# A change to a kernel

A Trainium2 kernel in Tile for eight cores. Each change is traced through the code before it is run; then its result is given, and at the end why.

## The inputs

From the reference program:

~~~python
kernel_name = 'mk_adaln_d1_jaxref_r8_361d2b'
~~~

The reference program's inputs, by name, type and shape, before any split over the cores:

~~~text
L0_attn_x: bfloat16 [2, 1024, 256]
L0_attn_wq: bfloat16 [256, 2048]
L0_attn_bq: bfloat16 [2048]
L0_attn_wkv: bfloat16 [256, 1024]
L0_attn_bkv: bfloat16 [1024]
L0_attn_wo: bfloat16 [2048, 256]
L0_ffn_gate_w: bfloat16 [8, 256]
L0_ffn_expert_w: bfloat16 [8, 256, 256]
L0_ffn_expert_b: bfloat16 [8, 256]
L0_c: bfloat16 [2, 256]
L0_wmod: bfloat16 [256, 1536]
~~~

## The kernel

This version passes the check below. Parts that the changes do not touch are left out, as marked.

~~~python
import ml_dtypes
import numpy as np
import concourse.bass as bass
from concourse import mybir
BF = mybir.dt.bfloat16
F32 = mybir.dt.float32
ALU = mybir.AluOpType
ACT = mybir.ActivationFunctionType
T = 1024
E = 256
D = 128
NH = 4
SCALE = float(1.0 / np.sqrt(128.0))
EPS = 1e-5
RL_MIN = 1e-30
RL_MAX = 1e30
# ... lines 17 to 47 left out
def kernel(tc, ins, outs):
# ... lines 49 to 58 left out
    with (
        tc.sbuf_pool(name="const", bufs=1) as cp,
        tc.sbuf_pool(name="work", bufs=2) as wp,
        tc.sbuf_pool(name="pp", bufs=14) as pp,
        tc.psum_pool(name="psS", bufs=3) as psS,
        tc.psum_pool(name="psO", bufs=1) as psO,
        tc.psum_pool(name="psM", bufs=2) as psM,
    ):
        V, S, P, G = nc.vector, nc.scalar, nc.tensor, nc.gpsimd
        x_sb = cp.tile([128, 8, E], BF, name="x_sb")
        x_res = cp.tile([128, 8, E], BF, name="x_res")
# ... lines 70 to 76 left out
        wo_sb = cp.tile([128, NH, E], BF, name="wo_sb")
        gw_sb = cp.tile([8, E], BF, name="gw_sb")
        eb_sb = cp.tile([8, E], BF, name="eb_sb")
        sel = cp.tile([128, 5, 128], BF, name="sel")
        ident = cp.tile([128, 128], BF, name="ident")
        ones_bf = cp.tile([128, 128], BF, name="ones_bf")
        eps_t = cp.tile([128, 1], F32, name="eps_t")
# ... lines 84 to 86 left out
        modT = cp.tile([128, 16, 4], F32, name="modT")
# ... lines 88 to 95 left out
        bT = cp.tile([128, 8], F32, name="bT")
        KT = cp.tile([128, T], BF, name="KT")
        QT = cp.tile([128, NH, T], BF, name="QT")
        rla = cp.tile([128, 8, NH], F32, name="rla")
        Va = cp.tile([128, 8, 130], BF, name="Va")
        wo_ga = cp.tile([128, NH, E], BF, name="wo_ga")
        gaR = cp.tile([128, E], BF, name="gaR")
# ... lines 103 to 120 stand in the diff
        fin_s = [cp.tile([128, 8, E], BF, name=f"fin_s{p}") for p in range(2)]
        mine_s = [cp.tile([128, E], BF, name=f"mine_s{p}") for p in range(2)]
        xb = x[0, :, :].rearrange("(n p) e -> p n e", p=128)
        wmod_r = wmod[:, :].rearrange("(k p) n -> p k n", p=128)
        with tc.collective(
            replica_groups=[list(range(8))],
            shared_outs=[WeT[:]] + [t[:] for t in rcv + fin + rcv_s + fin_s],
            sems=13,
        ) as cc, tc.manual_schedule():
            def all_gather(dst, src, sem):
                inc = cc.remote_dma_broadcast_einops(dst, src, remote_sem=sem, repeat="R p f -> S p R f")
                cc.wait_inc(sem, inc, acquire=[dst])
            def all_to_all(dst, src, sem):
                inc = cc.remote_dma_broadcast_einops(dst, src, remote_sem=sem, rearrange="R (S i) f -> S (R i) f")
# ... lines 135 to 149 left out
            nc.sync.dma_start(out=sel[:], in_=sel_d[:])
            nc.sync.dma_start(out=ew_sb[:], in_=ew[0, :, :].rearrange("(k p) d -> p k d", p=128))
            nc.sync.dma_start(out=wmod_sb[:, :, 768:1536], in_=wmod_r[:, :, 768:1536])
            for n in range(8):
                nc.sync.dma_start(
                    out=x_res[:, n, :], in_=x[0, n * 128 : (n + 1) * 128, :].rearrange("(i s) e -> s i e", s=8)
                )
            G.memset(ones_bf[:], 1.0)
            G.memset(eps_t[:], EPS)
            G.affine_select(
                out=ident[:], in_=ones_bf[:], pattern=[[1, 128]], compare_op=ALU.is_equal, fill=0.0, base=0,
                channel_multiplier=-1,
            )
            nc.gpsimd.dma_start(out=b6[0:4, :], in_=bq[:].rearrange("(h p) -> h p", p=128))
            nc.gpsimd.dma_start(out=b6[4:6, :], in_=bkv[:].rearrange("(o p) -> o p", o=2))
            G.memset(Va[:, :, 128:130], 1.0)
            nc.gpsimd.dma_start(out=gw_sb[:], in_=gate_w[:, :])
            nc.gpsimd.dma_start(out=eb_sb[:], in_=eb[:, :])
            G.memset(sbz[:], 0.0)
# ... lines 169 to 174 stand in the diff
                for _ in range(n):
                    P.matmul(pw[:], lhsT=warm[:, 0:128], rhs=warm[:], start=True, stop=True)
            def mod_matmuls(lo, hi, pool=psM, tag="m"):
                psm = pool.tile([128, 512], F32, tag=tag, name="ps_mod")
                for ch in range(lo, hi):
                    for k in range(2):
# ... lines 181 to 191 left out
            def mod_finish(lo, hi, v, hi_t):
                V.tensor_tensor(modT[:, lo:hi, 0:3], hi_t[:, 0 : hi - lo, 0:3], v[:, :, 3:6], ALU.add)
            reps = {}
            def rep_of(name, src, own=False):
                reps[name] = []
                for k in range(2):
                    t = cp.tile([128, 128], BF, name=f"rep_{name}{k}")
                    if own:
                        G.tensor_copy(t[:], src[:, k, 0:1].broadcast_to([128, 128]))
                    else:
                        G.tensor_copy(
                            t[:].rearrange("p (b m) -> p b m", b=2),
                            src[:, k, 1:3].unsqueeze(2).broadcast_to([128, 2, 64]),
                        )
                    reps[name].append(t)
            def row_of(name):
                psr = psM.tile([128, 512], F32, tag="m", name="ps_row")
                for k in range(2):
                    P.matmul(
                        psr[:, k * 128 : (k + 1) * 128], lhsT=reps[name][k][:], rhs=ident[:], start=True, stop=True
                    )
                return psr[:, 0:E]
            def stats(ns):
                sts = []
                for n in ns:
                    st = wp.tile([128, 6], F32, tag="st", bufs=4, name="st")
# ... lines 218 to 221 left out
            def rstd_of(dst, var):
                t1 = wp.tile([128, 8], F32, tag="lnv", name="lnv")
# ... lines 224 to 231 left out
            def ln_transposes(n, w, pool=psM, tags=("m", "m")):
# ... lines 233 to 236 left out
                for k in range(2):
                    P.transpose(pst[k][:, c : c + 128], xn[:, n, k * 128 : (k + 1) * 128], ident[:])
            def hT_evac(cs, both=False):
                V.tensor_scalar(hT[0][:, cs], pst[0][:], ca1[:, 0:1], modT[:, 0, 0:1], ALU.mult, ALU.add)
                if both:
                    V.tensor_scalar(hT[1][:, cs], pst[1][:], ca1[:, 1:2], modT[:, 1, 0:1], ALU.mult, ALU.add)
                else:
                    S.activation(hT[1][:, cs], pst[1][:], ACT.Identity, bias=modT[:, 1, 0:1], scale=ca1[:, 1:2])
            def proj(cs, w, dst, bias, eng, pool, tag):
                n = cs.stop - cs.start
                ps = pool.tile([128, 512], F32, tag=tag, name="ps_qk")
                for k in range(2):
                    P.matmul(
                        ps[:, 0:n], lhsT=w[:, k, :], rhs=hT[k][:, cs], start=(k == 0), stop=(k == 1 and eng != "act")
                    )
                if eng == "dve":
                    V.scalar_tensor_tensor(dst, ps[:, 0:n], bias, peT[:, cs], ALU.add, ALU.add)
                elif eng == "act":
                    P.matmul(ps[:, 0:n], lhsT=ident[:], rhs=peT[:, cs], start=False, stop=True)
                    S.activation(dst, ps[:, 0:n], ACT.Identity, bias=bias)
                else:
                    t = wp.tile([128, 512], BF, tag="qb", bufs=3, name="qb")
                    S.activation(t[:], ps[:], ACT.Identity, bias=bias)
                    V.tensor_tensor(dst, t[:], peT[:, cs], ALU.add)
            def k_proj(cs, eng, pool=psM, tag="m"):
                proj(cs, wkv_sb[:, :, 0:128], KT[:, cs], bT[:, 4:5], eng, pool, tag)
            def q_proj(cs, h, eng, pool=psS, tag="S"):
                proj(cs, wq_sb[:, :, h * 128 : (h + 1) * 128], QT[:, h, cs], bT[:, h : h + 1], eng, pool, tag)
            def v_proj(n0, n1, eng, pool=psM, tag="m"):
# ... lines 266 to 269 left out
                            psv[:, n - n0, :], lhsT=hT[k][:, n * 128 : (n + 1) * 128], rhs=wkv_sb[:, k, 128:256],
                            start=(k == 0), stop=(k == 1),
                        )
                if eng == "dve":
                    V.tensor_copy(Va[:, n0:n1, 0:128], psv[:])
                else:
# ... lines 276 to 281 stand in the diff
                    pss[:], lhsT=KT[:, kb * 128 : (kb + 1) * 128], rhs=QT[:, :, qt * 128 : (qt + 1) * 128],
                    start=True, stop=True,
                )
                pt = pp.tile([128, 512], BF, tag="P", name="pt")
                S.activation(pt[:], pss[:], ACT.Exp, scale=SCALE)
                if kb == qt:
                    dv = pt[:].rearrange("p (h q) -> p h q", h=NH)
                    G.affine_select(
                        out=dv, in_=dv, pattern=[[0, NH], [1, 128]], compare_op=ALU.is_ge, fill=0.0, base=0,
                        channel_multiplier=-1,
                    )
                pts[(qt, kb)] = pt
            def pv_unit(qt, kb, first, last):
                if first:
                    acc_o[0] = psO.tile([128, 512], F32, tag="oA", name="ps_oA")
# ... lines 297 to 312 stand in the diff
                    rl = rla[:, qt, 2 * i : 2 * i + 2]
                    V.reciprocal(rl, ov[:, :, 128])
                    rls.append(rl)
# ... lines 316 to 322 stand in the diff
                        V.tensor_tensor(
                            t[:], ovs[i][:, :, 0:128], rls[i].unsqueeze(2).broadcast_to([128, 2, 128]), ALU.mult
# ... lines 325 to 353 stand in the diff
                        psp[:, 0:E], lhsT=aT[h // 2][:, h % 2, :], rhs=wo_ga[:, h, :],
# ... lines 355 to 362 stand in the diff
                ps1 = psM.tile([128, 512], F32, tag="m", name="ps_x1")
                for t in range(4):
                    P.matmul(ps1[:, 0:E], lhsT=sel[:, t, :], rhs=src[t], start=(t == 0), stop=(t == 3))
                yield
                st = wp.tile([128, 6], F32, tag="st", bufs=4, name="st2")
                V.bn_stats(st[:], ps1[:, 0:E])
                mv2 = wp.tile([128, 2], F32, tag="mv2", name="mv2")
                V.bn_aggr(mv2[:], st[:])
                yield
                rs2 = wp.tile([128, 1], F32, tag="rs2", name="rs2")
                rstd_of(rs2[:], mv2[:, 1:2])
                xc = wp.tile([128, E], F32, tag="xc", name="xc")
                V.scalar_tensor_tensor(xc[:], ps1[:, 0:E], mv2[:, 0:1], cbR[:], ALU.subtract, ALU.mult)
                yield
                x1 = wp.tile([128, E], F32, tag="x1", name="x1")
                S.copy(x1[:], ps1[:, 0:E])
                h2 = wp.tile([128, E], BF, tag="h2", name="h2")
                V.scalar_tensor_tensor(h2[:], xc[:], rs2[:], sbR[:], ALU.mult, ALU.add)
                yield
                h2T = []
                if mode == WOVEN:
                    pst2 = psM.tile([128, 2, 128], BF, tag="m", name="ps_h2")
                    for k in range(2):
                        P.transpose(pst2[:, k, :], h2[:, k * 128 : (k + 1) * 128], ident[:])
                    t = wp.tile([128, 2, 128], BF, tag="h2Tw", name="h2Tw")
                    V.tensor_copy(t[:], pst2[:])
                    h2T = [t[:, 0, :], t[:, 1, :]]
                else:
                    for k in range(2):
                        pst2 = psM.tile([128, 128], BF, tag="m", name="ps_h2")
                        P.transpose(pst2[:], h2[:, k * 128 : (k + 1) * 128], ident[:])
                        t = wp.tile([128, 128], BF, tag=f"h2T{k}", name=f"h2T{k}")
                        if k == 0:
                            V.tensor_copy(t[:], pst2[:])
                        else:
                            S.copy(t[:], pst2[:])
                        h2T.append(t[:])
                yield
                psg = psM.tile([128, 512], F32, tag="m", name="ps_g")
                for k in range(2):
                    P.matmul(psg[:, 0:8], lhsT=h2T[k], rhs=gwT[:, k, :], start=(k == 0), stop=(k == 1))
                def y_mm(j):
                    if mode == WOVEN and j % 2 == 0:
                        psy = psO.tile([128, 512], F32, tag="acc", name="ps_y")
                    elif mode == WOVEN:
                        psy = psM.tile([128, 512], F32, tag="m", name="ps_y")
                    else:
                        psy = psS.tile([128, 512], F32, tag="S", name="ps_y")
# ... lines 411 to 416 left out
                psy = {}
                psy[0] = y_mm(0)
                yield
                lg_t = wp.tile([128, 8], F32, tag="lg", name="lg")
                V.tensor_copy(lg_t[:], psg[:, 0:8])
                lg = lg_t[:]
                mx = wp.tile([128, 8], F32, tag="mx", name="mx")
                V.max(mx[:], lg)
                nm = wp.tile([128, 1], F32, tag="nm", name="nm")
                V.tensor_scalar(nm[:], mx[:, 0:1], -1.0, None, ALU.mult)
                ee = wp.tile([128, 8], F32, tag="ee", name="ee")
                S.activation(ee[:], lg, ACT.Exp, bias=nm[:])
                yield
                ww = wp.tile([128, 8], F32, tag="ww", name="ww")
                sm = wp.tile([128, 1], F32, tag="sm", name="sm")
                V.scalar_tensor_tensor(ww[:], lg, mx[:, 1:2], ee[:], ALU.is_ge, ALU.mult, accum_out=sm[:])
                wb = wp.tile([128, 8], BF, tag="wb", name="wb")
                (V if mode == WOVEN else G).tensor_copy(wb[:], ww[:])
                psw = psM.tile([128, 128], BF, tag="m", name="ps_w")
                wT = wp.tile([8, 128], BF, tag="wT", name="wT")
                t1 = wp.tile([128, E], F32, tag="t1", name="t1")
                acc = wp.tile([128, E], F32, tag="acc", name="acc")
                def y_add(j):
                    for i in range(2):
                        e = 2 * j + i
                        y = psy[j][:, i * E : (i + 1) * E]
                        if e == 0:
                            V.tensor_scalar(acc[:], y, ww[:, 0:1], None, ALU.mult)
                        else:
                            V.scalar_tensor_tensor(acc[:], y, ww[:, e : e + 1], acc[:], ALU.mult, ALU.add)
                y_add(0)
                yield
                P.transpose(psw[0:8, :], wb[:], ident[:])
                V.tensor_copy(wT[:], psw[0:8, :])
                psy[1] = y_mm(1)
                y_add(1)
                yield
                psy[2] = y_mm(2)
                y_add(2)
                yield
                if mode == WOVEN:
                    psy[3] = psS.tile([128, 512], F32, tag="S", name="ps_y")
                    for k in range(2):
                        P.matmul(
                            psy[3][:], lhsT=h2T[k], rhs=WeT[:, 6:8, k, :], start=(k == 0), stop=(k == 1)
                        )
# ... lines 463 to 481 stand in the diff
                all_gather(fin[p][:], mine[p][:], sems[0])
            def sb_products():
                pss = psO.tile([128, 512], F32, tag="acc", name="ps_sbw")
                P.matmul(
                    pss[0:16, 0:E], lhsT=eb2[:].rearrange("p e b -> p (e b)"), rhs=eb_sb[:], start=True, stop=False
                )
                for n in range(16):
                    e, k = n // 2, n % 2
                    P.matmul(
                        pss[0:16, 0:E], lhsT=sbz[:, k, 16 * e : 16 * e + 16], rhs=WeT[:, e, k, :],
                        start=False, stop=(n == 15),
                    )
                    if n < 15:
# ... lines 495 to 569 stand in the diff
                wb = cp.tile([128, 8, 2], BF, name="wb2")
                G.tensor_tensor(
                    wb[:], ww[:].unsqueeze(2).broadcast_to([128, 8, 2]),
                    bstd[:].unsqueeze(1).broadcast_to([128, 8, 2]), ALU.mult,
                )
                psw = psM.tile([128, 128], BF, tag="m", name="ps_w")
                P.transpose(psw[0:16, :], wb[:].rearrange("p e b -> p (e b)"), ident[:])
                ys = cp.tile([128, 8, E], BF, name="ys")
                tmp = cp.tile([128, E], F32, name="ytmp")
# ... lines 579 to 603 stand in the diff
                    all_gather(fin[1][rows, :, :], mine[1][rows, :], sems[q])
                for q in range(4):
                    rows = slice(q * 32, q * 32 + 32)
                    t0 = 512 + (q % 2) * 256
                    ov = out[q // 2, t0 : t0 + 256, :].rearrange("(m r) e -> m (r e)", r=8)
                    (nc.sync, nc.scalar)[q % 2].dma_start(out=ov, in_=fin[1][rows, :, :].rearrange("p r e -> p (r e)"))
            def store(p, fin, eng):
                ov = out[:, p * 512 : (p + 1) * 512, :].rearrange("b (m r) e -> b m (r e)", r=8)
                eng.dma_start(out=ov, in_=fin[p][:].rearrange("p r e -> p (r e)"))
            def slow_path():
                pay_s = cp.tile([128, 8 * E], BF, name="pay_s")
                maskw = cp.tile([128, 2 * T], F32, name="maskw")
                G.memset(maskw[:], 3.0e38)
                G.affine_select(
                    out=maskw[:], in_=maskw[:], pattern=[[-1, 2 * T]], compare_op=ALU.is_ge, fill=-3.0e38,
                    base=T - 128, channel_multiplier=1,
                )
                with tc.For_i(0, 8, 1) as qt:
                    aTs = [wp.tile([128, 128], BF, tag=f"aTs{h}", name="aTs") for h in range(NH)]
                    for h in range(NH):
                        sm_t = wp.tile([128, T], F32, tag="sm_t", name="sm_t")
                        for i in range(2):
                            pss = psS.tile([128, 512], F32, tag="S", name="ps_ss")
                            P.matmul(
                                pss[:], lhsT=QT[:, h, bass.ds(qt * 128, 128)], rhs=KT[:, i * 512 : (i + 1) * 512],
                                start=True, stop=True,
                            )
                            V.scalar_tensor_tensor(
                                sm_t[:, i * 512 : (i + 1) * 512], pss[:], SCALE,
                                maskw[:, bass.ds((7 - qt) * 128 + i * 512, 512)], ALU.mult, ALU.min,
# ... lines 634 to 636 left out
                        pb = wp.tile([128, T], BF, tag="pb", name="pb")
                        ls = wp.tile([128, 1], F32, tag="ls", name="ls")
                        S.activation(pb[:], sm_t[:], ACT.Exp, bias=nmx[:], accum_out=ls[:])
                        psp_t = psM.tile([128, 8, 128], BF, tag="m", name="ps_pt")
                        for kb in range(8):
                            P.transpose(psp_t[:, kb, :], pb[:, kb * 128 : (kb + 1) * 128], ident[:])
# ... lines 643 to 655 left out
                    psp = psM.tile([128, 512], F32, tag="m", name="ps_ps")
# ... lines 657 to 664 left out
                for p in range(2):
                    src = [rcv_s[p][:, t * E : (t + 1) * E] for t in range(4)]
                    for _ in moe(p, SLOW, src, mine_s, fin_s, cc.sems[9 + p : 10 + p]):
# ... lines 668 to 677 left out
            lnv0 = wp.tile([128, 8], F32, tag="lnv", name="lnv")
# ... lines 679 to 682 left out
            for n in (2, 3):
                st = wp.tile([128, 6], F32, tag="st", bufs=4, name="st")
# ... lines 685 to 698 left out
            psm = psO.tile([128, 512], F32, tag="acc", name="ps_mod0")
            mods = [(j, ch, k) for j in range(2) for ch in range(4) for k in range(2)]
            for n, (j, ch, k) in enumerate(mods):
                P.matmul(
                    psm[:, ch * 4 : ch * 4 + 3], lhsT=wmod_sb[:, k, ch * 128 : (ch + 1) * 128],
                    rhs=s6[:, k, j * 3 : j * 3 + 3], start=(n == 0), stop=(j == 1 and k == 1),
                    skip_group_check=True,
# ... lines 706 to 713 left out
            psc2 = psO.tile([128, 512], BF, tag="acc", name="ps_c2")
# ... lines 715 to 727 left out
            def second_half():
                gsrc = modT[:, 4:16, :].rearrange("p (a b) c -> p a b c", a=2)[:, :, 0:2, 0:3]
                rstd_of(rstd[:, 4:8], mv[:, 4:8, 1])
                q_proj(qb, 0, "dve", psO, "acc")
# ... lines 732 to 735 left out
                yield
                q_proj(qb, 1, "act")
                q_proj(qb, 2, "dve")
                q_proj(qb, 3, "act", psM, "m")
                normalise(6)
                normalise(7)
                yield
                v, hi_t = mod_matmuls(4, 12, psO, "acc")
                for n in range(4, 8):
                    ln_transposes(n, 4)
                v_proj(2, 4, "act", psS, "S")
                mod_finish(4, 12, v, hi_t)
                hT_evac(hh, both=True)
                yield
                V.tensor_scalar(gc1[:, :, :, 0:3], gsrc, 0.0, 2.0, ALU.is_ge, ALU.mult)
                yield
                k_proj(hh, "dve")
                V.tensor_scalar(gc1[:, :, :, 0:3], gc1[:, :, :, 0:3], -1.0, None, ALU.add)
                yield
                q_proj(hh, 1, "dve")
                V.tensor_tensor(gc2[:, :, :, 0:3], gc1[:, :, :, 0:3], gsrc, ALU.mult)
                V.scalar_tensor_tensor(
                    gT[:, :, :, 0:3], gc2[:, :, :, 0:3], 0.25, gc1[:, :, :, 0:3], ALU.max, ALU.mult
                )
                rep_of("ga", gT[:, 0], own=True)
                yield
                q_proj(hh, 0, "dve", psM, "m")
                rep_of("sb", modT[:, 6:8, :])
                yield
                q_proj(hh, 3, "both")
                q_proj(hh, 2, "dve")
                S.copy(gaR[:], row_of("ga"))
                yield
                v_proj(4, 8, "act")
# ... lines 770 to 776 stand in the diff
                )
                yield
            def middle():
                psw = psM.tile([128, 2, E], BF, tag="m", name="ps_we")
                for ko in range(2):
                    for kd in range(2):
                        P.transpose(
                            psw[:, kd, ko * 128 : (ko + 1) * 128], ew_sb[:, ko, kd * 128 : (kd + 1) * 128], ident[:]
                        )
                V.tensor_copy(ewT[:], psw[:])
                all_gather(
                    WeT[:].rearrange("p r k f -> p r (k f)"), ewT[:].rearrange("p k f -> p (k f)"), cc.sems[0]
                )
                yield
                S.copy(sbR[:], row_of("sb"))
                yield
                S.activation(cbR[:], row_of("cb"), ACT.Identity, bias=1.0)
                yield
                S.copy(gbR[:], row_of("gb"))
                yield
                psg = psM.tile([128, 1024], BF, tag="m", name="ps_gw")
                for k in range(2):
                    P.transpose(psg[:, k * 8 : k * 8 + 8], gw_sb[:, k * 128 : (k + 1) * 128], ident[0:8, 0:8])
                V.tensor_copy(gwT[:], psg[:, 0:16].rearrange("p (k e) -> p k e", k=2))
                yield
                yield
                yield
# ... lines 804 to 811 stand in the diff
            LAG = 3
            NS = len(s_list)
            O_STEP = {0: 11, 1: 12, 2: 13, 3: 14, 4: 24, 5: 31}
            MOE0_AT = (19, 20, 21, 22, 24, 25, 26, 28, 29, 31)
            seq, n = [], 0
            for m in range(len(p_list) + LAG):
                n = m - LAG
                if m < NS:
                    seq.append(("S", m))
                if n >= 0:
                    seq.append(("P", n))
            i = 0
            while i < len(seq) - 2:
                kind, idx = seq[i]
                if kind == "P" and idx > 0 and p_list[idx][0] != p_list[idx - 1][0] and seq[i + 1][0] == "S":
                    seq[i], seq[i + 1] = seq[i + 1], seq[i]
                    i += 1
                    if p_list[idx][0] == 5:
                        m = next(m for m in range(i + 1, len(seq)) if seq[m][0] == "S")
# ... lines 831 to 836 left out
            moe0 = moe(0, WOVEN, [rcv[0][:, t * E : (t + 1) * E] for t in range(4)], mine, fin, cc.sems[4:5])
            step = -1
            for kind, idx in seq:
                if kind == "S":
                    step += 1
                    if s_list[idx] == (4, 4):
                        for _ in half:
                            pass
                        fillers = [middle()]
                    s_unit(*s_list[idx])
                    if step < LAG:
                        for f in fillers:
                            next(f, None)
                    continue
                qt, kb = p_list[idx]
                n = idx + LAG
                first = idx == 0 or p_list[idx - 1][0] != qt
                if not first:
                    pv_unit(qt, kb, False, kb == qt)
                if kb == qt and qt < 7:
# ... lines 857 to 863 stand in the diff
                    if what == "T":
                        o_transposes(q)
                    else:
                        out_proj(q)
                        if q == 3:
                            all_to_all(rcv[0][:], pay[0][:], cc.sems[1])
                        if q == 6:
                            all_to_all(rcv[1][:], pay[1][:], cc.sems[2])
                for f in fillers:
                    next(f, None)
                if n in MOE0_AT:
                    next(moe0)
# ... lines 876 to 914 stand in the diff
                slow_path()
~~~

## The check

Each version is built for the chip and then run in the instruction-level simulator with its race detector on. The run must end, and the outputs must be finite and agree with the reference within bounds. A version can fail by a data race, a semaphore race, a deadlock, NaN or inf, wrong values, a read of memory that it has not written, or a refusal by the build. The simulator fills memory that was never written with NaN and refuses most reads of bytes that still belong to an earlier tile. Tile gives a tile its slot at its first write; tiles of one tag take their slots in the order in which the code first writes them, while other ready work may be reordered; a deadlock over slots is found when the kernel is built.

## Change 1, to the kernel above

~~~diff
--- before.py
+++ after.py
@@ -103,18 +103,19 @@
         gwT = cp.tile([128, 2, 8], BF, name="gwT")
         bmask = cp.tile([128, 2], F32, name="bmask")
         eb2 = cp.tile([8, 8, 2], BF, name="eb2")
-        sb2 = cp.tile([128, 2, 2], BF, name="sb2")
         sbz = cp.tile([128, 2, 144], BF, name="sbz")
-        sg2 = cp.tile([2, 8], BF, name="sg2")
+        sgR = cp.tile([128, 8], F32, name="sgR")
+        selm = cp.tile([128, 4, 128], BF, name="selm")
+        qident = cp.tile([128, 128], BF, name="qident")
         sbW = cp.tile([16, E], BF, name="sbW")
         gbR = cp.tile([128, E], F32, name="gbR")
         cbR = cp.tile([128, E], F32, name="cbR")
         sbR = cp.tile([128, E], F32, name="sbR")
         WeT = cp.tile([128, 8, 2, E], BF, name="WeT")
         ewT = cp.tile([128, 2, E], BF, name="ewT")
-        PIECES = ((0, 4), (4, 3), (7, 1))
-        pay = [cp.tile([128, n * E + 2 * (q == 7)], BF, name=f"pay{q}") for q, n in PIECES]
-        rcv = [cp.tile([128, n * E + 2 * (q == 7)], BF, name=f"rcv{q}") for q, n in PIECES]
+        PIECES = ((0, 4, E), (4, 3, E + 2), (7, 1, E + 4))
+        pay = [cp.tile([128, n * w], BF, name=f"pay{q}") for q, n, w in PIECES]
+        rcv = [cp.tile([128, n * w], BF, name=f"rcv{q}") for q, n, w in PIECES]
         fin = [cp.tile([128, 8, E], BF, name=f"fin{p}") for p in range(2)]
         mine = [cp.tile([128, E], BF, name=f"mine{p}") for p in range(2)]
         rcv_s = [cp.tile([128, 4 * E], BF, name=f"rcv_s{p}") for p in range(2)]
@@ -169,6 +170,9 @@
             G.memset(bmask[:], 0.0)
             G.memset(bmask[0:64, 0:1], 1.0)
             G.memset(bmask[64:128, 1:2], 1.0)
+            G.memset(pay[1][:], 0.0)
+            G.tensor_scalar(qident[:], ident[:], 0.25, None, ALU.mult)
+            G.tensor_scalar(selm[:], sel[:, 0:4, :], 1.0 / E, None, ALU.mult)
             G.tensor_copy(eb2[:], ident[0:8, 0:8].unsqueeze(2).broadcast_to([8, 8, 2]))
             def warm_up(n, pool=psM, tag="m"):
                 pw = pool.tile([128, 512], F32, tag=tag, name="ps_warm")
@@ -276,6 +280,7 @@
                     S.copy(Va[:, n0:n1, 0:128], psv[:])
             pts = {}
             acc_o = {}
+            LAST_BANK = ((0, 0), (0, 1), (1, 0), (0, 2))
             def s_unit(qt, kb):
                 pss = psS.tile([128, 512], F32, tag="S", name="ps_s")
                 P.matmul(
@@ -297,16 +302,17 @@
                     acc_o[1] = psO.tile([128, 512], F32, tag="oB", name="ps_oB")
                 pt = pts.pop((qt, kb))
                 for h in range(NH):
+                    i, c = LAST_BANK[h] if qt == 7 else (h // 2, h % 2)
                     P.matmul(
-                        acc_o[h // 2][:, (h % 2) * 129 : (h % 2) * 129 + 129],
+                        acc_o[i][:, c * 129 : c * 129 + 129],
                         lhsT=pt[:, h * 128 : (h + 1) * 128],
                         rhs=Va[:, kb, 0:129],
-                        start=(first and h % 2 == 0),
+                        start=(first and c == 0),
                         stop=last,
                         skip_group_check=True,
                     )
             at_of, aT_of = {}, {}
-            def o_evac(qt, split=False):
+            def o_evac(qt):
                 at, rls, ovs = [], [], []
                 for i in range(2):
                     ov = acc_o[i][:, 0:258].rearrange("p (h c) -> p h c", h=2)
@@ -316,7 +322,7 @@
                     ovs.append(ov)
                 for i in range(2):
                     t = wp.tile([128, 2, 128], BF, tag=f"at{i}", name="at")
-                    if split and i == 1:
+                    if i == 1:
                         for h in range(2):
                             S.mul(t[:, h, :], ovs[i][:, h, 0:128], rls[i][:, h : h + 1])
                     else:
@@ -325,29 +331,66 @@
                         )
                     at.append(t)
                 at_of[qt] = at
-            def o_transposes(qt, split=False):
+            def o_transposes(qt):
                 at = at_of.pop(qt)
                 aT = [wp.tile([128, 2, 128], BF, tag=f"aT{i}", bufs=4, name="aT") for i in range(2)]
-                if split:
+                psa = psM.tile([128, NH, 128], BF, tag="m", name="ps_at")
+                for h in range(NH):
+                    P.transpose(psa[:, h, :], at[h // 2][:, h % 2, :], sel[:, 4, :])
+                for i in range(2):
+                    V.tensor_scalar(aT[i][:], psa[:, 2 * i : 2 * i + 2, :], bT[:, 5:6], None, ALU.add)
+                aT_of[qt] = aT
+            def last_evac():
+                ovs = [acc_o[0][:, 0:387].rearrange("p (h c) -> p h c", h=3), acc_o[1][:, 0:129]]
+                rl = rla[:, 7, :]
+                V.reciprocal(rl[:, 0:3], ovs[0][:, :, 128])
+                V.reciprocal(rl[:, 3:4], ovs[1][:, 128:129])
+                at01 = cp.tile([128, 2, 128], BF, name="at01")
+                at2 = cp.tile([128, 128], BF, name="at2")
+                at3 = cp.tile([128, 128], BF, name="at3")
+                V.tensor_tensor(
+                    at01[:], ovs[0][:, 0:2, 0:128], rl[:, 0:2].unsqueeze(2).broadcast_to([128, 2, 128]), ALU.mult
+                )
+                S.mul(at2[:], ovs[1][:, 0:128], rl[:, 3:4])
+                V.tensor_scalar(at3[:], ovs[0][:, 2, 0:128], rl[:, 2:3], None, ALU.mult)
+                return at01, at2, at3
+            def last_transposes(at01, at2, at3):
+                aT01 = cp.tile([128, 2, 128], BF, name="aT01")
+                aT2 = cp.tile([128, 128], BF, name="aT2")
+                aT3 = cp.tile([128, 128], BF, name="aT3")
+                pa = psM.tile([128, 2, 128], BF, tag="m", name="ps_a01")
+                pb = psS.tile([128, 128], BF, tag="S", name="ps_a2")
+                pc = psM.tile([128, 128], BF, tag="m", name="ps_a3")
+                for h in range(2):
+                    P.transpose(pa[:, h, :], at01[:, h, :], sel[:, 4, :])
+                P.transpose(pb[:], at2[:], sel[:, 4, :])
+                P.transpose(pc[:], at3[:], sel[:, 4, :])
+                V.tensor_scalar(aT01[:], pa[:], bT[:, 5:6], None, ALU.add)
+                S.activation(aT2[:], pb[:], ACT.Identity, bias=bT[:, 5:6])
+                V.tensor_scalar(aT3[:], pc[:], bT[:, 5:6], None, ALU.add)
+                return aT01[:, 0, :], aT01[:, 1, :], aT2[:], aT3[:]
+            def last_proj(aT):
+                hf = E // 2
+                ps = [psO.tile([128, 512], F32, tag="oAoB"[2 * i : 2 * i + 2], name="ps_lp") for i in range(2)]
+                P.matmul(ps[1][:, 0:hf], lhsT=qident[:], rhs=x_res[:, 7, hf:E], start=True, stop=False)
+                for h in range(NH):
                     for i in range(2):
-                        psa = psM.tile([128, 2, 128], BF, tag="m", name="ps_at")
-                        for h in range(2):
-                            P.transpose(psa[:, h, :], at[i][:, h, :], sel[:, 4, :])
-                        if i == 0:
-                            V.tensor_scalar(aT[i][:], psa[:], bT[:, 5:6], None, ALU.add)
-                        else:
-                            S.activation(aT[i][:], psa[:], ACT.Identity, bias=bT[:, 5:6])
-                else:
-                    psa = psM.tile([128, NH, 128], BF, tag="m", name="ps_at")
-                    for h in range(NH):
-                        P.transpose(psa[:, h, :], at[h // 2][:, h % 2, :], sel[:, 4, :])
-                    for i in range(2):
-                        V.tensor_scalar(aT[i][:], psa[:, 2 * i : 2 * i + 2, :], bT[:, 5:6], None, ALU.add)
-                aT_of[qt] = aT
+                        P.matmul(
+                            ps[i][:, 0:hf], lhsT=aT[h], rhs=wo_ga[:, h, i * hf : (i + 1) * hf],
+                            start=(h == 0 and i == 0), stop=(h == NH - 1),
+                        )
+                V.scalar_tensor_tensor(
+                    pay[2][:, 0:hf], x_res[:, 7, 0:hf], 0.25, ps[0][:, 0:hf], ALU.mult, ALU.add,
+                    accum_out=pay[2][:, E : E + 1],
+                )
+                S.activation(
+                    pay[2][:, hf:E], ps[1][:, 0:hf], ACT.Identity, accum_out=pay[2][:, E + 1 : E + 2]
+                )
             def out_proj(qt):
                 aT = aT_of.pop(qt)
-                piece = 0 if qt < 4 else 1 if qt < 7 else 2
-                q0 = PIECES[piece][0]
+                piece = 0 if qt < 4 else 1
+                q0, _, w = PIECES[piece]
+                c = (qt - q0) * w
                 psp = psM.tile([128, 512], F32, tag="m", name="ps_p")
                 for h in range(NH):
                     P.matmul(
@@ -355,8 +398,8 @@
                         start=(h == 0), stop=(h == NH - 1),
                     )
                 V.scalar_tensor_tensor(
-                    pay[piece][:, (qt - q0) * E : (qt - q0 + 1) * E], x_res[:, qt, :], 0.25, psp[:, 0:E],
-                    ALU.mult, ALU.add,
+                    pay[piece][:, c : c + E], x_res[:, qt, :], 0.25, psp[:, 0:E], ALU.mult, ALU.add,
+                    accum_out=pay[piece][:, c + E : c + E + 1] if piece else None,
                 )
             WOVEN, SLOW = range(2)
             def moe(p, mode, src, mine, fin, sems):
@@ -463,19 +506,20 @@
                     V.reciprocal(sm[:], sm[:])
                     yield
                     y7 = cp.tile([128, E], BF, name="y7")
-                    V.scalar_tensor_tensor(acc[:], psy[3][:, 0:E], ww[:, 6:7], acc[:], ALU.mult, ALU.add)
                     S.mul(y7[:], psy[3][:, E : 2 * E], ww[:, 7:8])
                     yield
+                    V.scalar_tensor_tensor(acc[:], psy[3][:, 0:E], ww[:, 6:7], acc[:], ALU.mult, ALU.add)
+                    yield
+                    psb = psS.tile([128, 512], F32, tag="S", name="ps_acc")
                 else:
                     psy[3] = y_mm(3)
                     y_add(3)
                     V.reciprocal(sm[:], sm[:])
-                psb = psM.tile([128, 512], F32, tag="m", name="ps_acc")
+                    psb = psM.tile([128, 512], F32, tag="m", name="ps_acc")
                 P.matmul(psb[:, 0:E], lhsT=wT[:], rhs=eb_sb[:], start=True, stop=(mode != WOVEN))
                 if mode == WOVEN:
                     P.matmul(psb[:, 0:E], lhsT=ident[:], rhs=y7[:], start=False, stop=True)
                 V.scalar_tensor_tensor(acc[:], psb[:, 0:E], 1.0, acc[:], ALU.mult, ALU.add)
-                yield
                 V.tensor_tensor(t1[:], acc[:], gbR[:], ALU.mult)
                 yield
                 V.scalar_tensor_tensor(mine[p][:], t1[:], sm[:], x1[:], ALU.mult, ALU.add)
@@ -495,75 +539,70 @@
                         yield
                 S.copy(sbW[:], pss[0:16, 0:E])
                 yield
-            def moe_last(src, sbp, other):
+            def moe_last(src, sbp):
                 def fill(n):
                     for _ in range(n):
                         next(sbp, None)
-                ps1 = psO.tile([128, 512], F32, tag="oA", name="ps_x1")
+                ps1 = [psM.tile([128, 512], F32, tag="m", name=f"ps_x{i}") for i in range(2)]
+                def x1_mm(t):
+                    for c in (E, E + 1):
+                        P.matmul(
+                            ps1[0][:, E : E + 1], lhsT=selm[:, t, :], rhs=src[t][:, c : c + 1],
+                            start=(t == 0 and c == E), stop=(t == 3 and c > E), skip_group_check=True,
+                        )
+                    for i in range(2):
+                        P.matmul(
+                            ps1[i][:, 0:E], lhsT=sel[:, t, :], rhs=src[t][:, 0:E], start=(t == 0 and i == 1),
+                            stop=(t == 3), skip_group_check=True,
+                        )
                 for t in range(3):
-                    P.matmul(ps1[:, 0:E], lhsT=sel[:, t, :], rhs=src[t], start=(t == 0), stop=False)
-                yield
-                P.matmul(ps1[:, 0:E], lhsT=sel[:, 3, :], rhs=src[3], start=False, stop=True)
-                st = wp.tile([128, 6], F32, tag="st", bufs=4, name="st2")
-                V.bn_stats(st[:], ps1[:, 0:E])
-                mv2 = wp.tile([128, 2], F32, tag="mv2", name="mv2")
-                V.bn_aggr(mv2[:], st[:])
+                    x1_mm(t)
+                    yield
+                x1_mm(3)
+                mean = cp.tile([128, 1], F32, name="mean")
+                V.tensor_copy(mean[:], ps1[0][:, E : E + 1])
                 xc = wp.tile([128, E], BF, tag="h2", name="xcb")
-                V.scalar_tensor_tensor(xc[:], ps1[:, 0:E], mv2[:, 0:1], cbR[:], ALU.subtract, ALU.mult)
+                V.scalar_tensor_tensor(xc[:], ps1[0][:, 0:E], ps1[0][:, E : E + 1], cbR[:], ALU.subtract, ALU.mult)
+                junk = cp.tile([128, E], BF, name="junk")
+                ssq = cp.tile([128, 1], F32, name="ssq")
+                S.activation(junk[:], ps1[1][:, 0:E], ACT.Square, bias=mean[:], scale=-1.0, accum_out=ssq[:])
                 lnv = cp.tile([128, 1], F32, name="lnv2")
                 rs = cp.tile([128, 1], F32, name="rs")
                 std = cp.tile([128, 1], F32, name="std")
-                S.activation(lnv[:], mv2[:, 1:2], ACT.Ln, bias=eps_t[:])
+                S.activation(lnv[:], ssq[:], ACT.Ln, bias=eps_t[:], scale=1.0 / E)
+                S.activation(rs[:], lnv[:], ACT.Exp, scale=-0.5)
                 S.activation(std[:], lnv[:], ACT.Exp, scale=0.5)
-                S.activation(rs[:], lnv[:], ACT.Exp, scale=-0.5)
-                x1 = wp.tile([128, E], F32, tag="x1", name="x1")
                 bstd = cp.tile([128, 2], BF, name="bstd")
-                V.tensor_scalar(bstd[:], bmask[:], std[:], None, ALU.mult)
-                next(other)
-                nrs = cp.tile([128, 1], F32, name="nrs")
-                G.tensor_scalar(nrs[:], rs[:], -1.0, None, ALU.mult)
-                hln = cp.tile([128, 1], F32, name="hln")
-                G.tensor_scalar(hln[:], lnv[:], -0.5, None, ALU.mult)
+                G.tensor_scalar(bstd[:], bmask[:], std[:], None, ALU.mult)
                 fill(18)
-                xT = []
+                pst2 = psS.tile([128, 2, 128], BF, tag="S", name="ps_h2")
                 for k in range(2):
-                    pst2 = (psM, psS)[k].tile([128, 128], BF, tag="mS"[k], name="ps_h2")
-                    P.transpose(pst2[:], xc[:, k * 128 : (k + 1) * 128], ident[:])
-                    t = wp.tile([128, 128], BF, tag=f"h2T{k}", name=f"h2T{k}")
-                    if k == 0:
-                        V.tensor_copy(t[:], pst2[:])
-                    else:
-                        S.copy(t[:], pst2[:])
-                    xT.append(t[:])
-                psd = psO.tile([128, 512], BF, tag="oB", name="ps_sd")
-                P.transpose(psd[0:2, 0:128], bstd[:], ident[:])
-                sdT = cp.tile([2, 128], BF, name="sdT")
-                V.tensor_copy(sdT[:], psd[0:2, 0:128])
-                for _ in other:
-                    pass
-                store(0, fin, nc.sync)
-                psg = psO.tile([128, 512], F32, tag="oB", name="ps_g")
+                    P.transpose(pst2[:, k, :], xc[:, k * 128 : (k + 1) * 128], ident[:])
+                xT = cp.tile([128, 2, 128], BF, name="xT")
+                V.tensor_copy(xT[:], pst2[:])
+                psg = psS.tile([128, 512], F32, tag="S", name="ps_g")
                 for k in range(2):
-                    P.matmul(psg[:, 0:8], lhsT=xT[k], rhs=gwT[:, k, :], start=(k == 0), stop=False)
-                P.matmul(psg[:, 0:8], lhsT=sdT[:], rhs=sg2[:], start=False, stop=True)
-                lg = psg[:, 0:8]
+                    P.matmul(psg[:, 0:8], lhsT=xT[:, k, :], rhs=gwT[:, k, :], start=(k == 0), stop=(k == 1))
                 psy = []
                 for j in range(4):
-                    if j == 3:
-                        psy.append(psO.tile([128, 512], F32, tag="oA", name="ps_y"))
-                    else:
-                        psy.append(psS.tile([128, 512], F32, tag="S", name="ps_y"))
+                    pool, tag = ((psS, "S"), (psO, "oA"), (psO, "oB"), (psS, "S"))[j]
+                    psy.append(pool.tile([128, 512], F32, tag=tag, name="ps_y"))
                     for k in range(2):
                         P.matmul(
-                            psy[j][:], lhsT=xT[k], rhs=WeT[:, 2 * j : 2 * j + 2, k, :], start=(k == 0), stop=(k == 1)
-                        )
-                S.copy(x1[:], ps1[:, 0:E])
+                            psy[j][:], lhsT=xT[:, k, :], rhs=WeT[:, 2 * j : 2 * j + 2, k, :],
+                            start=(k == 0), stop=(k == 1),
+                        )
+                x1 = cp.tile([128, E], BF, name="x1b")
+                S.copy(x1[:], ps1[1][:, 0:E])
+                lg_t = wp.tile([128, 8], F32, tag="lg", name="lg")
+                V.scalar_tensor_tensor(lg_t[:], psg[:, 0:8], rs[:], sgR[:], ALU.mult, ALU.add)
+                lg = lg_t[:]
                 mx = wp.tile([128, 8], F32, tag="mx", name="mx")
                 V.max(mx[:], lg)
                 nm = wp.tile([128, 1], F32, tag="nm", name="nm")
-                V.tensor_scalar(nm[:], mx[:, 0:1], nrs[:], hln[:], ALU.mult, ALU.add)
+                V.tensor_scalar(nm[:], mx[:, 0:1], -1.0, None, ALU.mult)
                 ee = wp.tile([128, 8], F32, tag="ee", name="ee")
-                S.activation(ee[:], lg, ACT.Exp, bias=nm[:], scale=rs[:])
+                S.activation(ee[:], lg, ACT.Exp, bias=nm[:])
                 ww = wp.tile([128, 8], F32, tag="ww", name="ww")
                 sm = wp.tile([128, 1], F32, tag="sm", name="sm")
                 V.scalar_tensor_tensor(ww[:], lg, mx[:, 1:2], ee[:], ALU.is_ge, ALU.mult, accum_out=sm[:])
@@ -579,25 +618,27 @@
                 def y(e):
                     return psy[e // 2][:, (e % 2) * E : (e % 2) * E + E]
                 V.tensor_scalar(tmp[:], y(0), ww[:, 0:1], None, ALU.mult)
-                for e in (2, 3, 6, 7):
-                    S.mul(ys[:, e, :], y(e), ww[:, e : e + 1])
+                wT = cp.tile([16, 128], BF, name="wT2")
+                for e in (2, 3, 6, 8, 7):
+                    if e == 8:
+                        S.copy(wT[:], psw[0:16, :])
+                    else:
+                        S.mul(ys[:, e, :], y(e), ww[:, e : e + 1])
+                V.scalar_tensor_tensor(ys[:, 1, :], y(1), ww[:, 1:2], tmp[:], ALU.mult, ALU.add)
                 V.tensor_scalar(ys[:, 4, :], y(4), ww[:, 4:5], None, ALU.mult)
-                V.scalar_tensor_tensor(ys[:, 1, :], y(1), ww[:, 1:2], tmp[:], ALU.mult, ALU.add)
                 V.tensor_scalar(ys[:, 5, :], y(5), ww[:, 5:6], None, ALU.mult)
-                wT = cp.tile([16, 128], BF, name="wT2")
-                S.copy(wT[:], psw[0:16, :])
                 V.reciprocal(sm[:], sm[:])
                 V.tensor_tensor(sm[:], sm[:], rs[:], ALU.mult)
                 psb = psO.tile([128, 512], F32, tag="acc", name="ps_acc")
-                order = (2, 3, 4, 1, 6, 7, 5, 8)
+                order = (2, 3, 1, 4, 6, 8, 5, 7)
                 for n, e in enumerate(order):
-                    if e == 8:
-                        P.matmul(psb[:, 0:E], lhsT=wT[:], rhs=sbW[:], start=False, stop=True)
-                    else:
-                        P.matmul(psb[:, 0:E], lhsT=ident[:], rhs=ys[:, e, :], start=(n == 0), stop=False)
-                t1 = wp.tile([128, E], F32, tag="t1", name="t1")
-                V.tensor_tensor(t1[:], psb[:, 0:E], gbR[:], ALU.mult)
-                V.scalar_tensor_tensor(mine[1][:], t1[:], sm[:], x1[:], ALU.mult, ALU.add)
+                    P.matmul(
+                        psb[:, 0:E], lhsT=wT[:] if e == 8 else ident[:], rhs=sbW[:] if e == 8 else ys[:, e, :],
+                        start=(n == 0), stop=(n == 7),
+                    )
+                t1 = cp.tile([128, E], BF, name="t1b")
+                V.scalar_tensor_tensor(t1[:], psb[:, 0:E], sm[:], gbR[:], ALU.mult, ALU.mult)
+                V.tensor_tensor(mine[1][:], t1[:], x1[:], ALU.add)
                 sems = cc.sems[5:7] + cc.sems[11:13]
                 for q in range(4):
                     rows = slice(q * 32, q * 32 + 32)
@@ -770,7 +811,6 @@
                 V.tensor_tensor(wo_ga[:], wo_sb[:], gaR[:].unsqueeze(1).broadcast_to([128, NH, E]), ALU.mult)
                 rep_of("cb", modT[:, 8:10, :])
                 rep_of("gb", gT[:, 1])
-                G.tensor_copy(sb2[:], modT[:, 6:8, 1:3])
                 G.tensor_copy(
                     sbz[:].rearrange("p k (e c) -> p k e c", c=18)[:, :, :, 0:2],
                     modT[:, 6:8, 1:3].unsqueeze(2).broadcast_to([128, 2, 8, 2]),
@@ -804,8 +844,8 @@
                 yield
                 pss = psM.tile([128, 512], F32, tag="m", name="ps_sg")
                 for k in range(2):
-                    P.matmul(pss[0:2, 0:8], lhsT=sb2[:, k, :], rhs=gwT[:, k, :], start=(k == 0), stop=(k == 1))
-                V.tensor_copy(sg2[:], pss[0:2, 0:8])
+                    P.matmul(pss[:, 0:8], lhsT=reps["sb"][k][:], rhs=gwT[:, k, :], start=(k == 0), stop=(k == 1))
+                V.tensor_copy(sgR[:], pss[:, 0:8])
                 yield
             s_list = [(qt, kb) for qt in range(8) for kb in [qt] + list(range(qt))]
             p_list = [(qt, kb) for qt in range(8) for kb in list(range(qt)) + [qt]]
@@ -857,7 +897,7 @@
                     if first:
                         pv_unit(qt, kb, True, True)
                         first = False
-                    o_evac(qt, split=True)
+                    o_evac(qt)
                     events.setdefault(n + 2, []).append(("T", qt))
                     events.setdefault(max(n + 4, O_STEP.get(qt, 0)), []).append(("O", qt))
                 for what, q in events.pop(n, []):
@@ -876,39 +916,43 @@
                 if first:
                     pv_unit(qt, kb, True, kb == qt)
             assert not events
-            o_evac(7, split=True)
+            ats = last_evac()
+            next(moe0)
+            next(moe0)
             for f in fillers:
                 for _ in f:
                     pass
             okc = cp.tile([128, 8 * NH], F32, name="okc")
             okb = cp.tile([128, 1], BF, name="okb")
             rlf = rla[:].rearrange("p q h -> p (q h)")
-            V.tensor_scalar(okc[:], rlf, RL_MAX, None, ALU.is_le)
-            V.scalar_tensor_tensor(okc[:], rlf, RL_MIN, okc[:], ALU.is_ge, ALU.mult, accum_out=okb[:])
+            G.tensor_scalar(okc[:], rlf, RL_MIN, RL_MAX, ALU.max, ALU.min)
+            V.scalar_tensor_tensor(okc[:], rlf, 1.0, okc[:], ALU.mult, ALU.is_equal, accum_out=okb[:])
+            W1 = E + 2
             sbp = sb_products()
+            last = moe_last([rcv[1][:, t * W1 : (t + 1) * W1] for t in range(3)] + [rcv[2][:, 0:W1]], sbp)
+            aTs7 = last_transposes(*ats)
+            next(last)
             next(moe0)
-            next(sbp)
-            o_transposes(7, split=True)
-            pso = psO.tile([128, 512], F32, tag="oB", name="ps_ok")
+            pso = psS.tile([128, 512], F32, tag="S", name="ps_ok")
             P.matmul(pso[:, 0:1], lhsT=ones_bf[:], rhs=okb[:], start=True, stop=True)
             V.tensor_scalar(
-                pay[2][:, E : E + 2], pso[:, 0:1].broadcast_to([128, 2]), float(128 * 8 * NH), None, ALU.is_equal
+                pay[2][:, E + 2 : E + 4], pso[:, 0:1].broadcast_to([128, 2]), float(128 * 8 * NH), None, ALU.is_equal
             )
-            next(moe0)
-            last = moe_last([rcv[1][:, t * E : (t + 1) * E] for t in range(3)] + [rcv[2][:, 0:E]], sbp, moe0)
-            next(last)
-            out_proj(7)
+            last_proj(aTs7)
             all_to_all(rcv[2][:], pay[2][:], cc.sems[3])
-            for _ in range(2):
-                next(sbp)
             next(moe0)
             for _ in range(2):
+                next(last)
+            for _ in range(5):
                 next(sbp)
+            for _ in moe0:
+                pass
+            store(0, fin, nc.sync)
             for _ in last:
                 pass
             bad_t = cp.tile([1, 1], mybir.dt.int32, name="bad")
-            psf = psO.tile([128, 512], F32, tag="oB", name="ps_flag")
-            P.matmul(psf[0:1, 0:1], lhsT=rcv[2][:, E : E + 1], rhs=ones_bf[:, 0:1], start=True, stop=True)
+            psf = psM.tile([128, 512], F32, tag="m", name="ps_flag")
+            P.matmul(psf[0:1, 0:1], lhsT=rcv[2][:, E + 2 : E + 3], rhs=ones_bf[:, 0:1], start=True, stop=True)
             V.tensor_scalar(bad_t[:], psf[0:1, 0:1], 128.0, None, ALU.not_equal)
             bad = nc.values_load(bad_t[0:1, 0:1], min_val=0, max_val=1)
             with tc.If(bad > 0):
~~~

### Trace

**Step 1. Hunks in order.**
- Tiles: `sb2` and `sg2` go. `sgR`, `selm`, `qident` arrive. `PIECES` carries widths, so pay/rcv become 4·256=1024, 3·258=774 and 260 columns.
- GpSimd setup: memset of `pay[1]`, `qident`=0.25·ident, `selm`=sel/256.
- `pv_unit`: `LAST_BANK` puts three heads in bank oA and one in oB for qt 7.
- `o_evac`/`o_transposes` lose `split`. New `last_evac`, `last_transposes`, `last_proj` (tags m, S, oA, oB).
- `out_proj`: row sums through `accum_out` for piece 1.
- `moe` WOVEN: a yield moves and `psb` goes to psS.
- `moe_last`: x1 in two psM banks, mean by matmul, variance by Square, new logits, `psy` slots, order and tail.
- `sb2` writer removed; `sgR` made from `reps["sb"]`.
- Tail: new call order, `okc` test, flag column E+2.

**Step 2. Head placement.** For qt 7, `LAST_BANK` gives h0 (0,0), h1 (0,1), h2 (1,0), h3 (0,2). `start=(first and c == 0)` fires for h0 on oA and h2 on oB. Does h1 or h3 lose data? On kb=0, h0 clears the bits of the whole oA bank, so h1 and h3 find them clear and overwrite, as the Trainium skill's PSUM page describes for `first_mm`. Middle kb=4 adds everywhere; kb=7 has stop. Columns end at 387 of 512. `last_evac` gives `rl[:,0:3]` to h0, h1, h3 and `rl[:,3]` to h2. `at2` uses `ovs[1]` with `rl[:,3:4]` (h2); `at3` uses `ovs[0][:,2]` with `rl[:,2:3]` (h3). The returned list is h0, h1, h2, h3, matching `wo_ga[:, h]`.

**Step 3. `last_proj`.** `"oAoB"[2*i : 2*i+2]` yields "oA" and "oB". Bank ps[1]: the `qident` matmul has start=True; then i=1 uses start False for all h and adds. Bank ps[0]: start at h=0. The residual for columns 128..255 is 0.25·x_res row p, the same row the vector form uses for columns 0..127. Each oA/oB tile waits for the accumulators' readers, all issued in `last_evac`.

**Step 4. Row sums.** Who writes column E+1 of each piece-1 block? `out_proj` writes c..c+E-1 and c+E, with c=0, 258, 516; column c+257 holds the zero from `G.memset(pay[1][:], 0.0)`. In pay[2], V writes 0..127 and 256, S writes 128..255 and 257, and the flag writes 258..259: all 260. Piece 0 passes `None`. The accumulator output is bf16: `okb` already is a bf16 `accum_out` of the same Vector instruction in the passing kernel. The Activation form into bf16 is new; the ScalarE tables page says the accumulator output works the same for bf16 or fp32 operands, but a builder check could lie in unseen lines. That doubt stays open. Rounding is about 2^-9 of each sum, a small error in the mean.

**Step 5. x1 and mean.** In ps1[0], t=0: column 256 with c=E has start=True and clears the bank. Then c=257 adds to column 256. The i=0 matmul into 0:256 has start False and overwrites clear bits. ps1[1] starts at t=0, i=1. Later t add. selm=sel/256 makes column 256 the mean. `rcv[2][:, 0:W1]` is 258 columns of 260, so slice 257:258 is inside.

**Step 6. Operands.** `xc` takes in0 and its pointer scalar from PSUM and `cbR` from SBUF; the PSUM page's limit is one PSUM tensor input, pointer scalars excluded. Square of (mean−x) accumulates to fp32 `ssq`; Ln with scale 1/256 and `eps_t` restores the variance. New GpSimd operands (`sel`, `ident`, `rlf`, `bmask`, `std`) are all SBUF. `rlf` comes from V and is complete after `last_evac`.

**Step 7. Logits and tail algebra.** Formerly (xc·gw + std·sg) was scaled by rs; now xc·gw·rs + sgR. `reps["sb"]` broadcasts batch 0 to columns 0..63 and batch 1 to 64..127, the split of `bmask`, so sgR is per row. `middle` fills it, and fillers are drained before `moe_last`. Output: (Σ y·ww + ww·std·sbW)·(rs/sm)·gbR + x1. Order (2,3,1,4,6,8,5,7) holds expert 0 inside ys[1], and stop falls on n=7.

**Step 8. Generator counts.** Does a bare `next(moe0)` run out? WOVEN yields: x1, bn, xc, h2, h2T, psy0, ee, y0, y1, y2 =10; then psy3, y7, acc, t1 =14. `MOE0_AT` has ten entries; the tail makes 2+1+1=14. The last lands on the yield before `mine`. `last` has three yields and gets 1+2. `sbp` takes five of sixteen, then `fill(18)` with a default.

**Step 9. psM slots, two.** Could ps1 starve something? pa and pc come first; both are read by V before `next(last)`. Then ps1[0] and ps1[1] hold both slots. Between there and the reads of ps1: `pso`, the woven `psb` and `pst2` are psS, `last_proj` is psO, `sbp` is acc. The next "m" is `ps_w`, after `xc` and the mean copy freed ps1[0]. `ps_flag` follows `S.copy(x1...)`. No cycle; that is why `psb` moved.

**Step 10. psS slots, three.** Order: psy[3] of moe0, ps_a2, pso, psb, ps_h2, ps_g, ps_y0, ps_y3. For psb it is enough that psy[3] is free: y7 is issued at the 12th step and the acc update at the 13th, both before. For ps_h2 ps_a2's Activation read is enough; for ps_g pso's V read; for ps_y0 psb's read; for ps_y3 the xT copy. Every reader is issued earlier. oA and oB for psy[1] and psy[2] wait on `last_proj`'s evacuations, also earlier. Tag acc: psy[2] of moe0, then the sbw bank, then ps_acc; `S.copy(sbW...)` is finished inside `fill(18)`.

**Step 11. Exchange and flag.** rcv[1] is filled at the q==6 event; `assert not events` precedes the tail, so x1 for t=0..2 reads landed data. t=3 comes after the piece-2 exchange. The flag is read from E+2, where it is written. `okc` clamps rlf to [1e-30, 1e30] and tests equality; 32 ones sum exactly in bf16, and 4096 is the compared total. Slow-path `moe` merely loses a yield, and its loop drains it.

**Step 12. Weighing.** Growth in SBUF is a few KiB; the total cannot be formed. No certain fault was found. The riskiest new access is the bf16 accumulator columns of pay, read as `src[t][:, c:c+1]`; the memset of `pay[1]` and the E+1 write in `last_proj` close it for contents. The remaining risk is a builder refusal of the Activation accumulation in bf16. The forecast is a pass.

Verdict before the run: it passes the check (chance of passing: 80 in 100).

### Result

The version was refused by the build.

~~~text
ValueError: Not accumulating in float32! This might be a precision bug. Fix or silence `with nc.allow_low_precision(reason=...):`
~~~

## Trying a fix

Steps 4 and 12 name it: the refusal "Not accumulating in float32!" fits the Activation in `last_proj`, whose `accum_out` is column E+1 of bf16 `pay[2]`. Vector's bf16 `okb` passed before. The sum needs a float32 tile, then a copy into the payload.

~~~diff
--- before.py
+++ after.py
@@ -384,7 +384,7 @@
                     accum_out=pay[2][:, E : E + 1],
                 )
-                S.activation(
-                    pay[2][:, hf:E], ps[1][:, 0:hf], ACT.Identity, accum_out=pay[2][:, E + 1 : E + 2]
-                )
+                asum = cp.tile([128, 1], F32, name="asum")
+                S.activation(pay[2][:, hf:E], ps[1][:, 0:hf], ACT.Identity, accum_out=asum[:])
+                V.tensor_copy(pay[2][:, E + 1 : E + 2], asum[:])
             def out_proj(qt):
                 aT = aT_of.pop(qt)
~~~

The Activation now accumulates into float32 `asum`, and the copy writes column E+1 before `all_to_all` sends `pay[2]`, so the column still holds the second half's sum. The cost is one small tile and one Vector instruction; no PSUM slot changes. The remaining risk is a fault hidden behind the refusal, such as a slot cycle in the new tail, or the Vector accumulators being checked as well, against which the passing `okb` form speaks. Chance of passing: 80 in 100.

The patched version passed the check.

The run confirms that moving the Activation's sum into float32 `asum` clears the refusal, with the Vector accumulators left in bf16; it was not run on a chip. The patch meets the build's rule: the accumulator output is float32, and a copy then rounds it into bf16 `pay[2]`. It makes the payload no more precise by design. The engine adds its fp32 results in its own accumulator in either form, and the peers still receive the sum in bf16, so the patch quiets the precision check. It gives up the direct write of column E+1, so the exchange also waits for a Vector copy. No other printed place needs mending.

## Why change 1 failed

The rule comes from the message: the builder wants an activation's accumulator output in float32 unless low precision is expressly allowed. The patched version changes the destination of that one sum and passes, while `pay[2][:, E : E + 1]`, `pay[piece][:, c + E : c + E + 1]` and `okb` stay bf16, so those `scalar_tensor_tensor` forms are not what it objects to. Before the change, `last_proj` and its activation sum did not exist.

On a chip. The build refuses this version, so no program exists and nothing reaches a chip.

The trace in hindsight. Step 4 met the deciding operand and left it open; Step 12 ranked the refusal as the remaining risk and still forecast a pass. The bf16 `okb` accumulator that Step 4 cited supports only the Vector `scalar_tensor_tensor` calls, as the trace itself said, so nothing printed vouched for the activation. The trace also misread the ScalarE tables page, which says that bf16 or fp32 operands and the accumulator output work the same whichever table is read, not that the accumulator works the same for either dtype; and the page describes the engine, not the builder.

The printed code gave a warning: the other printed activation accumulators, `ls` and `ssq`, are `F32`. The check's description also lists refusal by the build as a failure. Comparing the dtype of `pay` with those two would have singled out this line.

The trace named no second fault, and the patched version, which passed, showed none.

To carry over. When a change adds `accum_out` to an activation, read the dtype of the destination tile: one that is not float32, such as bf16 here, is refused unless the call stands under `nc.allow_low_precision`. A bf16 `accum_out` that builds on a Vector `scalar_tensor_tensor` does not vouch for it.
